# Acceptance tolerance of the iterated chunk scan, plus a clean-up of the scan's engine loops and semaphore list

A Trainium2 kernel in raw Bass, reviewed for correctness before it was run.

## The reference

~~~python
import numpy as np
import jax
import jax.numpy as jnp
def _softmax(x, axis=-1):
    return jax.nn.softmax(x, axis=axis)
def _gelu(x):
    return jax.nn.gelu(x, approximate=True)
def _silu(x):
    return jax.nn.silu(x)
def _sigmoid(x):
    return jax.nn.sigmoid(x)
def _layernorm(x, axis=-1, eps=1e-05):
    m = jnp.mean(x, axis=axis, keepdims=True)
    v = jnp.var(x, axis=axis, keepdims=True)
    return (x - m) / jnp.sqrt(v + eps)
def _scatter_add(tgt, idx, src, axis=0):
    return tgt.at[idx].add(src)
def _segment_sum(src, seg, n):
    return jax.ops.segment_sum(src, seg, n)
kernel_name = 'mk_macaron_d1_jaxref_r8_1c05da'
def setup_inputs(seed: int=0):
    np.random.seed(seed)
    _w = jnp.asarray
    def _L0_attn_setup():
        import jax, jax.numpy as jnp
        import numpy as np
        LR = 0.001
        def _mlp(params, h):
            W1, b1, W2, b2 = params
            return jax.nn.silu(h @ W1 + b1) @ W2 + b2
        key = jax.random.key(seed)
        ks = jax.random.split(key, 6)
        B, S, D = (8, 256, 128)
        sc = 1.0 / np.sqrt(D)
        x = jax.random.normal(ks[0], (B, S, D), dtype=jnp.float32)
        W_Q = jax.random.normal(ks[1], (D, D), dtype=jnp.float32) * sc
        W_KV = jax.random.normal(ks[2], (D, 2 * D), dtype=jnp.float32) * sc
        W1 = jax.random.normal(ks[3], (D, D), dtype=jnp.float32) * sc
        b1 = jnp.zeros((D,), dtype=jnp.float32)
        W2 = jax.random.normal(ks[4], (D, D), dtype=jnp.float32) * sc
        b2 = jnp.zeros((D,), dtype=jnp.float32)
        return {'x': x, 'W_Q': W_Q, 'W_KV': W_KV, 'W1': W1, 'b1': b1, 'W2': W2, 'b2': b2}
    _L0_attn_in = _L0_attn_setup()
    def _L0_ffn_setup():
        import jax, jax.numpy as jnp
        import numpy as np
        TOP_K = 2
        def _mlp(x, w_fc, w_proj):
            return jnp.square(jax.nn.relu(x @ w_fc.T)) @ w_proj.T
        key = jax.random.key(seed)
        ks = jax.random.split(key, 6)
        B, S, D, E = (4, 256, 128, 8)
        d_ff = 4 * D
        x = jax.random.normal(ks[0], (B, S, D), dtype=jnp.float32)
        router_w = jax.random.normal(ks[1], (E, D), dtype=jnp.float32) * 0.02
        w_fc = jax.random.normal(ks[2], (E, d_ff, D), dtype=jnp.float32) * 0.02
        w_proj = jax.random.normal(ks[3], (E, D, d_ff), dtype=jnp.float32) * 0.02
        shared_fc = jax.random.normal(ks[4], (d_ff, D), dtype=jnp.float32) * 0.02
        shared_proj = jax.random.normal(ks[5], (D, d_ff), dtype=jnp.float32) * 0.02
        return {'x': x, 'router_w': router_w, 'w_fc': w_fc, 'w_proj': w_proj, 'shared_fc': shared_fc, 'shared_proj': shared_proj}
    _L0_ffn_in = _L0_ffn_setup()
    _d = {'L0_attn_x': _L0_attn_in['x'], 'L0_attn_W_Q': _L0_attn_in['W_Q'], 'L0_attn_W_KV': _L0_attn_in['W_KV'], 'L0_attn_W1': _L0_attn_in['W1'], 'L0_attn_b1': _L0_attn_in['b1'], 'L0_attn_W2': _L0_attn_in['W2'], 'L0_attn_b2': _L0_attn_in['b2'], 'L0_ffn_router_w': _L0_ffn_in['router_w'], 'L0_ffn_w_fc': _L0_ffn_in['w_fc'], 'L0_ffn_w_proj': _L0_ffn_in['w_proj'], 'L0_ffn_shared_fc': _L0_ffn_in['shared_fc'], 'L0_ffn_shared_proj': _L0_ffn_in['shared_proj']}
    _x0 = _d['L0_attn_x']
    _d['L0_attn_x'] = jax.random.normal(jax.random.fold_in(jax.random.key(seed), 1), (2, 1024, 128), dtype=_x0.dtype)
    del _x0
    return _d
def reference(L0_attn_x, L0_attn_W_Q, L0_attn_W_KV, L0_attn_W1, L0_attn_b1, L0_attn_W2, L0_attn_b2, L0_ffn_router_w, L0_ffn_w_fc, L0_ffn_w_proj, L0_ffn_shared_fc, L0_ffn_shared_proj):
    def _L0_attn_ref(x, W_Q, W_KV, W1, b1, W2, b2):
        import jax, jax.numpy as jnp
        import numpy as np
        LR = 0.001
        def _mlp(params, h):
            W1, b1, W2, b2 = params
            return jax.nn.silu(h @ W1 + b1) @ W2 + b2
        kv = x @ W_KV
        k, v = jnp.split(kv, 2, axis=-1)
        k = jnp.swapaxes(k, 0, 1)
        v = jnp.swapaxes(v, 0, 1)
        def loss_fn(params, k_t, v_t):
            return jnp.mean((_mlp(params, k_t) - v_t) ** 2)
        def step(params, kvt):
            k_t, v_t = kvt
            g = jax.grad(loss_fn)(params, k_t, v_t)
            new_params = tuple((p - LR * gp for p, gp in zip(params, g)))
            return (new_params, None)
        params, _ = jax.lax.scan(step, (W1, b1, W2, b2), (k, v))
        q = x @ W_Q
        return _mlp(params, q)
    def _L0_ffn_ref(x, router_w, w_fc, w_proj, shared_fc, shared_proj):
        import jax, jax.numpy as jnp
        import numpy as np
        TOP_K = 2
        def _mlp(x, w_fc, w_proj):
            return jnp.square(jax.nn.relu(x @ w_fc.T)) @ w_proj.T
        B, S, D = x.shape
        E = router_w.shape[0]
        T = B * S
        flat = x.reshape(T, D)
        logits = flat @ router_w.T
        probs = jax.nn.softmax(logits.astype(jnp.float32), axis=-1)
        topk_p, topk_i = jax.lax.top_k(probs, TOP_K)
        topk_w = (topk_p / jnp.maximum(topk_p.sum(-1, keepdims=True), 1e-09)).astype(flat.dtype)
        combine = jnp.zeros((T, E), dtype=flat.dtype)
        combine = combine.at[jnp.arange(T)[:, None], topk_i].add(topk_w)
        out = jnp.zeros_like(flat)
        for e in range(E):
            out = out + _mlp(flat, w_fc[e], w_proj[e]) * combine[:, e:e + 1]
        out = out + _mlp(flat, shared_fc, shared_proj)
        return out.reshape(B, S, D)
    x = L0_attn_x
    x = x + 0.5 * _L0_ffn_ref(_layernorm(x, axis=-1), L0_ffn_router_w, L0_ffn_w_fc, L0_ffn_w_proj, L0_ffn_shared_fc, L0_ffn_shared_proj)
    x = x + _L0_attn_ref(_layernorm(x, axis=-1), L0_attn_W_Q, L0_attn_W_KV, L0_attn_W1, L0_attn_b1, L0_attn_W2, L0_attn_b2)
    x = x + 0.5 * _L0_ffn_ref(_layernorm(x, axis=-1), L0_ffn_router_w, L0_ffn_w_fc, L0_ffn_w_proj, L0_ffn_shared_fc, L0_ffn_shared_proj)
    return x
_drawn_inputs = setup_inputs
def setup_inputs(seed=0):
    import zlib
    import numpy as np
    out = dict(_drawn_inputs(seed))
    spreads = {'L0_attn_b1': (0.0, 0.1), 'L0_attn_b2': (0.0, 0.1)}
    factors = {'L0_attn_W_KV': 4.576,
     'L0_ffn_router_w': 3.979,
     'L0_ffn_w_fc': 3.785,
     'L0_ffn_w_proj': 3.454}
    for name, (base, spread) in spreads.items():
        noise = np.random.default_rng([zlib.crc32(name.encode()), seed]).standard_normal(out[name].shape)
        drawn = base * np.exp(spread * noise) if base else spread * noise
        out[name] = jnp.asarray(drawn.astype(out[name].dtype))
    for name, factor in factors.items():
        out[name] = (out[name] * factor).astype(out[name].dtype)
    return out
~~~

## The kernel before

This version passed the check below.

Parts that the change does not touch are left out, as marked.

~~~python
from contextlib import ExitStack
import concourse.bass as bass
from concourse import mybir
ALU = mybir.AluOpType
ACT = mybir.ActivationFunctionType
AX = mybir.AxisListType
F32 = mybir.dt.float32
F32R = mybir.dt.float32r
I32 = mybir.dt.int32
U32 = mybir.dt.uint32
P = 128
B = 2
S = 1024
T = B * S
STEPS = P // B
NBLK = T // P
GRP = 4
NG = NBLK // GRP
COLS = GRP * P
E = 8
TOPK = 2
FJ = 4
NHID = (E + 1) * FJ
BUFS = 3
PAIR = 2
NPAIR = NBLK // PAIR
PCOLS = PAIR * P
PBUFS = 6
PBANKS = 2
PLAG = 5
ITERS = 7
COARSE = 3
PASSES = PAIR * ITERS
FIRST = 4
FILL = 5 * (PASSES - 4)
TOL = 0.0
LR = 1e-3
GRAD = LR * 2.0 / (B * P)
EPS = 1e-5
def mk_macaron(nc, x, wq, wkv, w1, b1, w2, w2t, b2, router, experts, out):
    with ExitStack() as ctx:
        def sb(name, shape, dt=F32):
            return ctx.enter_context(nc.sbuf_tensor(name, shape, dt))
        def psum(name):
            return ctx.enter_context(nc.psum_tensor(name, [P, 512], F32))
        def sem(name):
            return ctx.enter_context(nc.semaphore(name))
        bank = [psum(f"bank{i}") for i in range(8)]
        res = sb("res", [P, NBLK, P])
        ln = sb("ln", [P, NBLK, P])
        ln_t = sb("ln_t", [P, T])
        w_hi = sb("w_hi", [P, E + 1, 2, FJ * P], F32R)
        w_lo = sb("w_lo", [P, E + 1, 2, FJ * P], F32R)
        stage = sb("stage", [P, (E + 1) * 2 * FJ * P])
        router_sb = sb("router_sb", [P, E])
        wq_sb = sb("wq_sb", [P, P])
        wkv_sb = sb("wkv_sb", [P, 2 * P])
        w1_sb = sb("w1_sb", [P, P])
        w2_sb = sb("w2_sb", [P, P])
        w2t_sb = sb("w2t_sb", [P, P])
        b1_sb = sb("b1_sb", [P, 1])
        b2_sb = sb("b2_sb", [P, 1])
        ident = sb("ident", [P, P])
        nmask = sb("nmask", [P, B, STEPS])
        rowmask = sb("rowmask", [P, STEPS])
        iota_e = sb("iota_e", [P, NBLK, E])
        ones = sb("ones", [P, 64])
        stats = sb("stats", [P, NBLK, 6])
        mv = sb("mv", [P, NBLK, 2])
# ... lines 70 to 96 left out
        k_t, v_t = stage[:, 0:T], stage[:, T:2 * T]
        k_rows = stage[:, 2 * T:3 * T].rearrange("p (b d) -> p b d", d=P)
        kk = stage[:, 3 * T:4 * T].rearrange("p (b d) -> p b d", d=P)
        q_out = stage[:, 4 * T:4 * T + 2 * COLS].rearrange("p (b n) -> p b n", n=COLS)
        krow_now = sb("krow_now", [P, P])
        v_now = sb("v_now", [P, P])
        sg = sb("sg", [P, P])
        a_t = sb("a_t", [P, P])
        a_rows = sb("a_rows", [P, P])
        aa = sb("aa", [P, P])
        e_t = sb("e_t", [P, P])
        a_r, a_rows_r, aa_r, e_r, ee_r = (sb(n, [P, P], F32R) for n in ("a_r", "a_rows_r", "aa_r", "e_r", "ee_r"))
        w1_r, w2_r, w2t_r, k_r, kk_r = (sb(n, [P, P], F32R) for n in ("w1_r", "w2_r", "w2t_r", "k_r", "kk_r"))
        ed_rows_r = sb("ed_rows_r", [P, 2, 2, P], F32R)
        ed_rows = sb("ed_rows", [P, 3, 2, P])
        th = sb("th", [P, P])
        slope_rows = sb("slope_rows", [P, P])
        b1_half = sb("b1_half", [P, 1])
        ee = sb("ee", [P, P])
        slope_u = sb("slope_u", [P, P])
        slope = sb("slope", [P, P])
        gap = sb("gap", [P, 2, P])
        gap_sq = sb("gap_sq", [P, 4, P])
        norms_now = sb("norms_now", [P, 4])
        norms = sb("norms", [P, 4])
        nrm = sb("nrm", [1, 4])
        good = sb("good", [1, 2])
        n_good = sb("n_good", [1, 1])
        flag = sb("flag", [1, 1], I32)
        x_in = sem("x_in")
        weights_in = sem("weights_in")
        consts_made = sem("consts_made")
        dve_step = sem("dve_step")
        pool_step = sem("pool_step")
        ln_done = sem("ln_done")
        lnT_done = sem("lnT_done")
        lnT_copied = sem("lnT_copied")
        logits_done = sem("logits_done")
        shifted_done = sem("shifted_done")
        exp_done = sem("exp_done")
        root_done = sem("root_done")
        xs_done = sem("xs_done")
        xsT_done = sem("xsT_done")
        xsT_hi = sem("xsT_hi")
        xsT_lo = sem("xsT_lo")
        hid_mm_done = sem("hid_mm_done")
        relu_done = sem("relu_done")
        sq_done = sem("sq_done")
        hi_done = sem("hi_done")
        lo_even_done = sem("lo_even_done")
        lo_odd_done = sem("lo_odd_done")
        w_in = [sem(f"w_in{k}") for k in range(E + 1)]
        w_hi_done = sem("w_hi_done")
        w_lo_done = sem("w_lo_done")
        out_mm_done = sem("out_mm_done")
        outT_copied = sem("outT_copied")
        out_rows_done = sem("out_rows_done")
        res_done = sem("res_done")
        p_xs_done = sem("p_xs_done")
        p_xsT_done = sem("p_xsT_done")
        p_xsT_hi = sem("p_xsT_hi")
        p_xsT_lo = sem("p_xsT_lo")
        p_hid_mm_done = sem("p_hid_mm_done")
        p_relu_done = sem("p_relu_done")
        p_sq_done = sem("p_sq_done")
        p_hi_done = sem("p_hi_done")
        p_lo_done = sem("p_lo_done")
# ... lines 164 to 182 left out
        h_done = sem("h_done")
        a_done = sem("a_done")
        y_done = sem("y_done")
        athT_done = sem("athT_done")
        arows_done = sem("arows_done")
        aa_mm_done = sem("aa_mm_done")
        aa_done = sem("aa_done")
        e_done = sem("e_done")
        ee_mm_done = sem("ee_mm_done")
        ee_done = sem("ee_done")
        th_done = sem("th_done")
        slope_step = sem("slope_step")
        eT_done = sem("eT_done")
        erows_done = sem("erows_done")
        half_done = sem("half_done")
        slope_done = sem("slope_done")
        da_done = sem("da_done")
        d_done = sem("d_done")
        upd_done = sem("upd_done")
        params_done = sem("params_done")
# ... lines 203 to 230 left out
        def dve_link(dve, ins, at):
            at[0] += 1
            ins.then_inc(dve_step, 1)
            dve.wait_ge(dve_step, at[0])
        def silu_rest(dst, pre, bias, gate):
            return nc.vector.scalar_tensor_tensor(dst, pre, bias, gate, ALU.add, ALU.mult)
        def col(block):
            return bass.ds(block * P, P)
        def rsqrt(dve, at, n):
            X, Y, Z = rs_x[:, 0:n], rs_y[:, 0:n], rs_t[:, 0:n]
            dve_link(dve, nc.vector.tensor_scalar(Z.bitcast(I32), X.bitcast(I32), 1, None, ALU.logical_shift_right), at)
            dve_link(dve, nc.vector.tensor_scalar(Y.bitcast(I32), Z.bitcast(I32), -1.0, float(0x5F3759DF),
                                                  ALU.mult, ALU.add), at)
            for _ in range(3):
                dve_link(dve, nc.vector.tensor_tensor(Z, X, Y, ALU.mult), at)
                dve_link(dve, nc.vector.scalar_tensor_tensor(Z, Z, -0.5, Y, ALU.mult, ALU.mult), at)
                dve_link(dve, nc.vector.scalar_tensor_tensor(Y, Z, 1.5, Y, ALU.add, ALU.mult), at)
        def norm_stats(dve, at, g):
            for b in range(g * GRP, (g + 1) * GRP):
# ... lines 250 to 259 left out
        def normalise(dve, at):
            dve.wait_ge(dve_step, at[0])
            dve_link(dve, nc.vector.tensor_scalar(rs_x[:, 0:NBLK], mv[:, :, 1], EPS, None, ALU.add), at)
            rsqrt(dve, at, NBLK)
            for b in range(NBLK):
                nc.vector.tensor_scalar(ln[:, b, :], res[:, b, :], mv[:, b, 0:1], rs_y[:, b:b + 1],
                                        ALU.subtract, ALU.mult).then_inc(ln_done, 1)
        def route(dve, at, f):
# ... lines 268 to 274 left out
            dve.wait_ge(exp_done, f + 1)
            dve_link(dve, nc.vector.tensor_reduce(stat1[:], probs[:], AX.X, ALU.add), at)
            dve_link(dve, nc.vector.reciprocal(stat2[:], stat1[:]), at)
            dve_link(dve, nc.vector.tensor_tensor(probs[:], probs[:], stat2[:].unsqueeze(2).to_broadcast(n3),
# ... lines 279 to 285 left out
            dve_link(dve, nc.vector.tensor_copy(topif[:], topi[:]), at)
            dve_link(dve, nc.vector.tensor_tensor(stat1[:], top[:, :, 0], top[:, :, 1], ALU.add), at)
            dve_link(dve, nc.vector.tensor_scalar(stat1[:], stat1[:], 1e-9, None, ALU.max), at)
            dve_link(dve, nc.vector.reciprocal(stat2[:], stat1[:]), at)
# ... lines 290 to 300 left out
            dve_link(dve, last, at)
            nc.vector.tensor_tensor(root[:, :, 1:], comb[:], pick[:], ALU.add).then_inc(root_done, 1)
        def add_out_rows(dve, u, g):
            dve.wait_ge(out_rows_done, u + 2)
            r = res[:].rearrange("p b d -> p (b d)")[:, bass.ds(g * COLS, COLS)]
            return nc.vector.tensor_tensor(r, r, bank[5][:], ALU.add).then_inc(res_done, 1)
        def split_matmul(out_ap, w_h, w_l, x_h, x_l, start, stop):
            nc.tensor.matmul(out_ap, w_h, x_h, start=start, stop=False)
# ... lines 309 to 380 left out
        def act_ffn(act, f):
# ... lines 382 to 388 left out
            for g in range(NG):
                n = f * NG + g
                act.wait_ge(lnT_done, n + 1)
                nc.scalar.copy(ln_t[:, g * COLS:(g + 1) * COLS], bank[g % 2][:]).then_inc(lnT_copied, 1)
            if f == 0:
                split_weights(range(5, E + 1))
# ... lines 395 to 399 left out
        def act_ffn_group(act, g, first, last):
            n0 = g * NHID
            def transposed(k):
                act.wait_ge(xsT_done, g * (E + 1) + (k + 1 + 2))
                nc.scalar.copy(xs_hi[:, xs_buf(k), :], bank[4][:]).then_inc(xsT_hi, 1)
            def squared(m):
                act.wait_ge(relu_done, n0 + (m + 1 + BUFS))
# ... lines 407 to 471 left out
        def act_fill(act, n, slots):
            def transposed(k):
                act.wait_ge(p_xsT_done, n * (E + 1) + (k + 1 + 2))
                nc.scalar.copy(xs_hi[:, k % 2, 0:PCOLS], bank[7][:, 0:PCOLS]).then_inc(p_xsT_hi, 1)
            def squared(m):
                act.wait_ge(p_relu_done, n * NHID + (m + 1 + PBANKS))
# ... lines 478 to 482 left out
            for m in hidden_of(slots):
# ... lines 484 to 492 left out
                if j == 0 and k < E:
                    transposed(k + 1)
        def dve_fill(dve, n, slots):
            def rest_of_transposed(k):
                dve.wait_ge(p_xsT_hi, n * (E + 1) + (k + 1))
# ... lines 498 to 528 left out
        def act_next(act, n, part):
# ... lines 530 to 533 left out
            elif part == "ln":
                act.wait_ge(ln1T_done, n + 1)
                nc.scalar.copy(ln_t[:, cols], bank[7][:, 0:PCOLS]).then_inc(ln1T_copied, 1)
            elif part == "k":
                act.wait_ge(kv_mm_done, 2 * n + 1)
                nc.scalar.copy(k_new[:], bank[4][:, 0:PCOLS]).then_inc(kcol_done, 1)
            elif part == "k_rows":
                nc.scalar.copy(k_rows[:, bass.ds(n * PAIR, PAIR), :].rearrange("p b d -> p (b d)"),
# ... lines 542 to 568 left out
        NORM_STEPS = 15
        PARAMS_AHEAD = 4
        def dve_next(dve, n, part):
            X, Y, Z = rs_x[:, 0:PAIR], rs_y[:, 0:PAIR], rs_t[:, 0:PAIR]
# ... lines 573 to 578 left out
            if part == "res":
                dve.wait_ge(p_out_rows_done, n + 1)
                rows = res[:].rearrange("p b d -> p (b d)")[:, bass.ds(n * PCOLS, PCOLS)]
                link(nc.vector.tensor_tensor(rows, rows, bank[7][:, 0:PCOLS], ALU.add))
            elif part == "stats":
                for b in range(PAIR):
# ... lines 585 to 591 left out
            elif part == "seed":
                link(nc.vector.tensor_scalar(X, mv[:, 0:PAIR, 1], EPS, None, ALU.add))
                link(nc.vector.tensor_scalar(Z.bitcast(I32), X.bitcast(I32), 1, None, ALU.logical_shift_right))
                link(nc.vector.tensor_scalar(Y.bitcast(I32), Z.bitcast(I32), -1.0, float(0x5F3759DF),
                                             ALU.mult, ALU.add))
            elif part.startswith("newton"):
                link(nc.vector.tensor_tensor(Z, X, Y, ALU.mult))
                link(nc.vector.scalar_tensor_tensor(Z, Z, -0.5, Y, ALU.mult, ALU.mult))
                link(nc.vector.scalar_tensor_tensor(Y, Z, 1.5, Y, ALU.add, ALU.mult))
            elif part == "ln":
                for b in range(PAIR):
# ... lines 603 to 612 left out
            elif part == "kk":
                dve.wait_ge(kk_mm_done, n + 1)
                nc.vector.scalar_tensor_tensor(
                    kk[:, bass.ds(n * PAIR, PAIR), :], bank[4][:, 0:PCOLS].rearrange("p (b d) -> p b d", d=P), 1.0,
                    nmask[:].rearrange("p b t -> p (b t)").unsqueeze(1).to_broadcast([P, PAIR, P]),
                    ALU.add, ALU.mult).then_inc(kk_done, 1)
        QY_BANK = (4, 6, 7, 0)
        def coarse(i):
            return 1 <= i <= COARSE
        def kind(full, rounded, i):
            return rounded if coarse(i) else full
        def buf(i):
            return 2 if i == ITERS - 1 else i % 2
        def mm(out_bank, lhs_t, rhs, start=True, stop=True):
            return nc.tensor.matmul(out_bank[:, 0:P], lhs_t, rhs, start=start, stop=stop)
        mask = nmask[:].rearrange("p b t -> p (b t)")
        W = 2 * FJ * P
        block = ctx.enter_context(nc.Block())
# ... lines 631 to 652 left out
        def _(pool):
# ... lines 654 to 657 left out
            nc.gpsimd.memset(root[:], 1.0)
            nc.gpsimd.memset(ed_rows[:], 0.0)
            pool.sem_inc(p_lo_done, PBUFS)
            nc.gpsimd.memset(ones[:], 1.0).then_inc(consts_made, 1)
# ... lines 662 to 701 left out
                    if j == 0 and k <= E:
                        scale(k, g)
                    elif j == 0 and not last:
                        scale(k - E - 1, g + 1)
            ffn_groups(pool, ffn_group)
        @block.scalar
        def _(act):
            act.sem_inc(relu_done, BUFS)
            act.sem_inc(outT_copied, 1)
            act.sem_inc(p_relu_done, PBANKS)
            act.sem_inc(p_outT_copied, 1)
            act.sem_inc(krows_copied, 1)
            act_ffn(act, 0)
            def scan_pair(b, n):
                def side(t, point):
                    if n is None:
                        u = t - 2
                        if point == "e" and u in range(T // PCOLS):
                            act.wait_ge(q_done, u + 1)
                            nc.scalar.copy(ln_t[:, u * PCOLS:(u + 1) * PCOLS],
                                           bank[4 + u % 2][:, 0:PCOLS]).then_inc(q_copied, 1)
                        return
                    act_fill(act, n, {"a": (), "rows": (5 * t - 1, 5 * t), "slope": (5 * t + 1,),
                                      "e": (5 * t + 2, 5 * t + 3)}[point])
                    for part in {(PASSES - 4, "a"): ("out",), (PASSES - 1, "a"): ("ln",),
                                 (PASSES - 1, "slope"): ("k",)}.get((t, point), ()):
                        act_next(act, n, part)
                for q in range(PAIR):
                    c = b * PAIR + q
                    for i in range(ITERS):
                        n1 = c * ITERS + (i + 1)
                        t = q * ITERS + i
                        act.wait_ge(h_done, n1)
                        nc.scalar.activation(kind(a_t, a_r, i)[:], bank[0][:, 0:P], ACT.Silu, bias=b1_sb[:]).then_inc(a_done, 1)
                        if i == 0:
                            act.wait_ge(half_done, c + 1)
                        nc.scalar.activation(th[:], bank[0][:, 0:P], ACT.Tanh, bias=b1_half[:],
                                             scale=0.5).then_inc(th_done, 1)
                        side(t, "a")
                        if t == 0:
                            act.wait_ge(kT_done, b + 1)
                        act.wait_ge(athT_done, n1)
                        nc.scalar.copy(kind(a_rows, a_rows_r, i)[:], bank[3][:, 0:P]).then_inc(arows_done, 1)
                        side(t, "rows")
                        if t == 0:
                            act_next(act, b, "k_rows")
                        side(t, "slope")
                        if i == 0:
                            act.wait_ge(krows_copied, b + 2)
                            act.wait_ge(upd_done, 5 * c + 1)
                        act.wait_ge(eT_done, n1)
                        if i in (1, ITERS - 1):
                            act.wait_ge(gap_step, 2 * c + 1 + (i > 1))
                        nc.scalar.copy(kind(ed_rows, ed_rows_r, i + 1)[:, buf(i), 0, :], bank[3][:, 2 * P:3 * P]).then_inc(erows_done, 1)
                        if i == 0:
                            nc.scalar.copy(krow_now[:], k_rows[:, bass.ds(c, 1), :].rearrange("p a d -> p (a d)"))\
                              .then_inc(know_done, 1)
                            nc.scalar.copy(w1_r[:], w1_sb[:]).then_inc(round_act, 1)
                            nc.scalar.copy(k_r[:], k_t[:, col(c)]).then_inc(round_act, 1)
                        side(t, "e")
            act_fill(act, 0, range(FILL))
            for part in ("out", "ln", "k"):
                act_next(act, 0, part)
            act.wait_ge(params_in, 16 * 7)
            act.wait_ge(kcol_done, 1)
            nc.scalar.activation(unused[:], k_new[:, 0:1], ACT.Silu)
            with act.Fori(0, NPAIR - 1) as b:
                scan_pair(b, b + 1)
            scan_pair(NPAIR - 1, None)
            act.wait_ge(flag_done, 1)
            ok = act.value_load(flag[0:1, 0:1], min_val=0, max_val=1)
            with act.If(ok == 0):
                act.wait_ge(params_in, 16 * 12)
                with act.Fori(0, NBLK) as c:
                    act.wait_ge(s_upd, c * STEPS + 1)
                    nc.scalar.copy(krow_now[:], k_rows[:, bass.ds(c, 1), :].rearrange("p a d -> p (a d)"))\
                      .then_inc(s_know, 1)
                    with act.Fori(0, STEPS) as t:
                        n1 = c * STEPS + t + 1
                        act.wait_ge(s_h, n1)
                        nc.scalar.activation(sg[:], bank[0][:, 0:P], ACT.Sigmoid, bias=b1_sb[:]).then_inc(s_sg, 1)
                        act.wait_ge(s_aT, n1)
                        nc.scalar.copy(a_rows[:], bank[5][:, 0:P]).then_inc(s_arows, 1)
                        act.wait_ge(s_slopeT, n1)
                        nc.scalar.copy(slope_rows[:], bank[7][:, 0:P]).then_inc(s_sloperows, 1)
                act.wait_ge(s_params, 5 * S + 1)
            for g in range(NG):
                act.wait_ge(qh_done, g + 1)
                nc.scalar.activation(q_hid[g], bank[g][:], ACT.Silu, bias=b1_sb[:]).then_inc(qa_done, 1)
            for g in range(NG):
                act.wait_ge(qy_done, g + 1)
                if g >= 2:
                    act.wait_ge(out_rows_done, g)
                nc.scalar.activation(q_out[:, g % 2, :], bank[QY_BANK[g]][:], ACT.Identity,
                                     bias=b2_sb[:]).then_inc(outT_copied, 1)
            act_ffn(act, 1)
        @block.vector
        def _(dve):
# ... lines 800 to 803 left out
                dve.sem_inc(starts_at_1, 1)
            dve.sem_inc(params_done, PARAMS_AHEAD)
            def update(params, signal):
                for w, sums, count in params:
                    dve.wait_ge(upd_done if signal is params_done else s_upd, count)
                    nc.vector.tensor_tensor(w, w, sums, ALU.subtract).then_inc(signal, 1)
            def half_bias(c):
                dve.wait_ge(params_done, 5 * c + 1)
                nc.vector.tensor_scalar(b1_half[:], b1_sb[:], 0.5, None, ALU.mult).then_inc(half_done, 1)
            def targets(c):
                dve.wait_ge(params_done, 5 * c + 3)
                nc.vector.tensor_scalar(v_now[:], v_t[:, col(c)], b2_sb[:], GRAD, ALU.subtract,
                                        ALU.mult).then_inc(vnow_done, 1)
            def compare(u, parts):
                new, old = ed_rows[:, buf(ITERS - 1)], ed_rows[:, buf(ITERS - 2)]
                for part in parts:
                    if part == 0:
                        nc.vector.tensor_tensor(gap[:], new, old, ALU.subtract).then_inc(gap_step, 1)
                    elif part < 5:
                        k = part - 1
                        x = (new[:, 0], new[:, 1], gap[:, 0, :], gap[:, 1, :])[k]
                        dve.wait_ge(gap_step, 2 * u + 1)
                        ins = nc.vector.tensor_tensor_reduce(gap_sq[:, k, :], x, x, 1.0, 0.0, ALU.mult, ALU.add,
                                                             norms_now[:, k:k + 1])
                        if part == 4:
                            ins.then_inc(gap_step, 1)
                    elif part == 5:
                        dve.wait_ge(gap_step, 2 * u + 2)
                        nc.vector.tensor_tensor(norms[:], norms[:], norms_now[:], ALU.add).then_inc(gap_done, 1)
            def scan_pair(b, n):
                def side(t, point):
                    if n is None:
                        return
                    dve_fill(dve, n, {"start": (5 * t - 2,), "y": (), "d": (5 * t - 1, 5 * t),
                                      "ee": (5 * t + 1, 5 * t + 2)}[point])
                    for part in {(PASSES - 4, "ee"): ("res",), (PASSES - 3, "start"): ("stats",),
                                 (PASSES - 3, "d"): ("aggr",), (PASSES - 3, "ee"): ("seed", "newton0"),
                                 (PASSES - 2, "d"): ("newton1",),
                                 (PASSES - 2, "ee"): ("newton2", "ln"),
                                 (PASSES - 1, "ee"): ("v", "k")}.get((t, point), ()):
                        dve_next(dve, n, part)
                for q in range(PAIR):
                    c = b * PAIR + q
                    for i in range(ITERS):
                        n1 = c * ITERS + (i + 1)
                        t = q * ITERS + i
                        side(t, "start")
                        side(t, "y")
                        if i == 0:
                            dve.wait_ge(vnow_done, c + 1)
                        dve.wait_ge(y_done, n1)
                        nc.vector.scalar_tensor_tensor(kind(e_t, e_r, i)[:], bank[1][:, 0:P], GRAD, v_now[:], ALU.mult,
                                                       ALU.subtract).then_inc(e_done, 1)
                        if i < ITERS - 1:
                            dve.wait_ge(aa_mm_done, c * (ITERS - 1) + (i + 1))
                            nc.vector.scalar_tensor_tensor(kind(aa, aa_r, i + 1)[:], bank[0][:, 0:P], 1.0, mask, ALU.add,
                                                           ALU.mult).then_inc(aa_done, 1)
                        dve.wait_ge(arows_done, n1)
                        rows_now = kind(a_rows, a_rows_r, i)[:].bitcast(F32)
                        nc.vector.scalar_tensor_tensor(slope_u[:], rows_now, 1.0, bank[3][:, P:2 * P], ALU.subtract,
                                                       ALU.mult).then_inc(slope_step, 1)
                        dve.wait_ge(slope_step, n1)
                        nc.vector.scalar_tensor_tensor(slope_rows[:], slope_u[:], 1.0, rows_now, ALU.subtract,
                                                       ALU.subtract).then_inc(slope_done, 1)
                        if t == 0:
                            dve_next(dve, b, "kk")
                        side(t, "d")
                        dve.wait_ge(da_done, n1)
                        dve.wait_ge(slope_done, n1)
                        if i in (1, ITERS - 1):
                            dve.wait_ge(gap_step, 2 * c + 1 + (i > 1))
                        nc.vector.scalar_tensor_tensor(kind(ed_rows, ed_rows_r, i + 1)[:, buf(i), 1, :], bank[2][:, 0:P], -0.5, slope_rows[:],
                                                       ALU.mult, ALU.mult).then_inc(d_done, 1)
                        if i < ITERS - 1:
                            if t == 0:
                                dve.wait_ge(kk_done, b + 1)
                            dve.wait_ge(ee_mm_done, c * (ITERS - 1) + (i + 1))
                            nc.vector.tensor_tensor(kind(ee, ee_r, i + 1)[:], bank[1][:, 0:P], mask, ALU.mult).then_inc(ee_done, 1)
                        if i == 0:
                            nc.vector.tensor_copy(kk_r[:], kk[:, bass.ds(c, 1), :].rearrange("p a d -> p (a d)"))\
                              .then_inc(round_dve, 1)
                            dve.wait_ge(params_done, 5 * c + 4)
                            nc.vector.tensor_copy(w2_r[:], w2_sb[:]).then_inc(round_dve, 1)
                            nc.vector.tensor_copy(w2t_r[:], w2t_sb[:]).then_inc(round_dve, 1)
                        if i < 6:
                            compare(c, (i,))
                        side(t, "ee")
                    more = n is not None or q < PAIR - 1
                    update(((w1_sb[:], bank[0][:, 0:P], 5 * c + 3), (b1_sb[:], bank[0][:, P:P + 1], 5 * c + 3),
                            (w2_sb[:], bank[3][:, 0:P], 5 * c + 5), (b2_sb[:], bank[3][:, P:P + 1], 5 * c + 5)),
                           params_done)
                    if more:
                        half_bias(c + 1)
                    update(((w2t_sb[:], bank[1][:, 0:P], 5 * c + 6),), params_done)
                    if more:
                        if q == PAIR - 1:
                            dve.wait_ge(vcol_done, n + 1)
                        targets(c + 1)
            dve.wait_ge(x_in, 16 * B)
            dve.wait_ge(consts_made, 2 + B)
            for g in range(NG):
                stats_there = norm_stats(dve, at, g)
            for g in range(NG):
                norm_moments(dve, at, g, stats_there)
            normalise(dve, at)
            route(dve, at, 0)
            dve_fill(dve, 0, range(FILL))
            for part in ("res", "stats", "aggr", "seed", "newton0", "newton1", "newton2", "ln", "v", "k"):
                dve_next(dve, 0, part)
            dve.wait_ge(vcol_done, 1)
            dve.wait_ge(params_in, 16 * 7)
# ... lines 915 to 921 left out
            dve_link(dve, nc.vector.tensor_copy(nrm[:], bank[7][0:1, 0:4]), at)
            dve_link(dve, nc.vector.scalar_tensor_tensor(good[:], nrm[:, 0:2], TOL * TOL, nrm[:, 2:4],
                                                         ALU.mult, ALU.is_ge), at)
            dve_link(dve, nc.vector.tensor_tensor(n_good[:], good[:, 0:1], good[:, 1:2], ALU.mult), at)
# ... lines 926 to 929 left out
            with dve.If(ok == 0):
                dve.wait_ge(params_in, 16 * 12)
                with dve.Fori(0, NBLK) as c:
                    with dve.Fori(0, STEPS) as t:
# ... lines 934 to 939 left out
                        dve.wait_ge(s_sg, n + 1)
                        silu_rest(a_t[:], bank[0][:, 0:P], b1_sb[:], sg[:]).then_inc(s_a, 1)
                        dve.wait_ge(s_y, n + 1)
                        nc.vector.scalar_tensor_tensor(e_t[:], bank[1][:, 0:P], GRAD, v_now[:], ALU.mult,
                                                       ALU.subtract).then_inc(s_e, 1)
                        dve.wait_ge(s_a, n + 1)
                        nc.vector.scalar_tensor_tensor(slope_u[:], sg[:], 1.0, a_t[:], ALU.subtract,
                                                       ALU.mult).then_inc(s_step, 1)
                        dve.wait_ge(s_step, 3 * n + 2)
                        nc.vector.tensor_tensor(slope[:], sg[:], slope_u[:], ALU.subtract).then_inc(s_slope, 1)
                        dve.wait_ge(s_eT, n + 1)
                        nc.vector.tensor_scalar(ed_rows[:, 0, 0, :], bank[6][:, 0:P], own, None,
                                                ALU.mult).then_inc(s_ed, 1)
                        dve.wait_ge(s_da, n + 1)
                        dve.wait_ge(s_sloperows, n + 1)
                        nc.vector.tensor_tensor(ed_rows[:, 1, 1, :], bank[2][:, 0:P], slope_rows[:],
                                                ALU.mult).then_inc(s_step, 1)
                        dve.wait_ge(s_step, 3 * n + 3)
                        nc.vector.tensor_scalar(ed_rows[:, 0, 1, :], ed_rows[:, 1, 1, :], own, None,
                                                ALU.mult).then_inc(s_ed, 1)
                        update(((w2_sb[:], bank[3][:, 0:P], n + 2), (w2t_sb[:], bank[4][:, 0:P], n + 2),
                                (b2_sb[:], bank[6][:, 0:1], n + 2), (w1_sb[:], bank[0][:, 0:P], n + 2),
                                (b1_sb[:], bank[5][:, 0:1], n + 2)), s_params)
                dve.wait_ge(s_params, 5 * S + 1)
            for g in range(NG):
# ... lines 965 to 1003 left out
        def _(pe):
# ... lines 1005 to 1017 left out
            def scan_pair(b, n):
                def side(t, *slots):
                    if n is None:
                        if slots[0] == 3 and t - 2 in range(T // PCOLS):
# ... lines 1022 to 1027 left out
                for q in range(PAIR):
                    c = b * PAIR + q
                    for i in range(ITERS):
                        n1 = c * ITERS + (i + 1)
                        t = q * ITERS + i
                        old = buf(i - 1)
                        if i == 0:
                            pe.wait_ge(params_done, 5 * c + 1)
# ... lines 1036 to 1038 left out
                        else:
                            pe.wait_ge(aa_done, c * (ITERS - 1) + i)
                            if i == 1:
                                pe.wait_ge(round_act, 2 * c + 2)
# ... lines 1043 to 1045 left out
                            else:
                                mm(bank[0], w1_sb[:], k_t[:, col(c)], stop=False)
                            pe.wait_ge(d_done, c * ITERS + i)
                            if t == 1:
                                pe.wait_ge(kk_done, b + 1)
                            kk_now = kk_r[:] if coarse(i) else kk[:, bass.ds(c, 1), :].rearrange("p a d -> p (a d)")
                            mm(bank[0], kind(ed_rows, ed_rows_r, i)[:, old, 1, :], kk_now,
                               start=False).then_inc(h_done, 1)
                            pe.wait_ge(ee_done, c * (ITERS - 1) + i)
                            pe.wait_ge(erows_done, c * ITERS + i)
                            mm(bank[1], kind(ed_rows, ed_rows_r, i)[:, old, 0, :], kind(aa, aa_r, i)[:], stop=False)
                        side(t, 0)
                        pe.wait_ge(a_done, n1)
                        if i == 0:
                            pe.wait_ge(params_done, 5 * c + 4)
                        a_now, e_now = kind(a_t, a_r, i)[:], kind(e_t, e_r, i)[:]
                        if i == 1:
                            pe.wait_ge(round_dve, 3 * c + 3)
                        mm(bank[1], kind(w2_sb, w2_r, i)[:], a_now, start=(i == 0)).then_inc(y_done, 1)
                        nc.tensor.transpose(bank[3][:, 0:P], a_now.bitcast(F32), ident[:])
                        pe.wait_ge(th_done, n1)
# ... lines 1067 to 1074 left out
                        pe.wait_ge(e_done, n1)
                        mm(bank[2], e_now, kind(w2t_sb, w2t_r, i)[:], start=(i == 0)).then_inc(da_done, 1)
                        if i < ITERS - 1:
                            mm(bank[1], e_now, e_now).then_inc(ee_mm_done, 1)
# ... lines 1079 to 1086 left out
                    pe.wait_ge(know_done, c + 1)
                    pe.wait_ge(d_done, (c + 1) * ITERS)
                    mm(bank[0], krow_now[:], d_last).then_inc(upd_done, 1)
                    nc.tensor.matmul(bank[0][:, P:P + 1], d_last, ones[:, 0:1], start=True, stop=True)\
                      .then_inc(upd_done, 1)
                    pe.wait_ge(erows_done, (c + 1) * ITERS)
                    mm(bank[3], a_rows[:], e_last).then_inc(upd_done, 1)
                    nc.tensor.matmul(bank[3][:, P:P + 1], e_last, ones[:, 0:1], start=True, stop=True)\
# ... lines 1095 to 1112 left out
            with pe.If(ok == 0):
                pe.wait_ge(params_in, 16 * 12)
                with pe.Fori(0, NBLK) as c:
                    with pe.Fori(0, STEPS) as t:
# ... lines 1117 to 1120 left out
                        pe.wait_ge(s_a, n + 1)
                        mm(bank[1], w2_sb[:], a_t[:]).then_inc(s_y, 1)
                        nc.tensor.transpose(bank[5][:, 0:P], a_t[:], ident[:]).then_inc(s_aT, 1)
                        pe.wait_ge(s_e, n + 1)
                        mm(bank[2], e_t[:], w2t_sb[:]).then_inc(s_da, 1)
# ... lines 1126 to 1149 left out
def kernel(**inputs):
# ... lines 1151 to 1171 left out
    args = {n: nc.dram_tensor(n, v.shape, mybir.dt.from_np(v.dtype), kind="ExternalInput").ap()
            for n, v in arrays.items()}
    out = nc.dram_tensor("out", (B, S, P), F32, kind="ExternalOutput").ap()
# ... lines 1175 to 1178 left out
~~~

## The change

The attention layer's 1024 sequential gradient steps are solved in 16 chunks of 64 steps by seven fixed-point passes. A step-by-step fallback runs when the last two passes differ too much. This version sets the relative tolerance of that test to 3e-5, so that a converged scan is kept and the serial loop is skipped. It also drops a semaphore and a filler call that do no work, and wraps long lines.

~~~diff
--- before.py
+++ after.py
@@ -32,9 +32,9 @@
 COARSE = 3
 PASSES = PAIR * ITERS
 FIRST = 4
 FILL = 5 * (PASSES - 4)
-TOL = 0.0
+TOL = 3e-5
 LR = 1e-3
 GRAD = LR * 2.0 / (B * P)
 EPS = 1e-5
 def mk_macaron(nc, x, wq, wkv, w1, b1, w2, w2t, b2, router, experts, out):
@@ -126,9 +126,8 @@
         x_in = sem("x_in")
         weights_in = sem("weights_in")
         consts_made = sem("consts_made")
         dve_step = sem("dve_step")
-        pool_step = sem("pool_step")
         ln_done = sem("ln_done")
         lnT_done = sem("lnT_done")
         lnT_copied = sem("lnT_copied")
         logits_done = sem("logits_done")
@@ -731,9 +730,10 @@
                     for i in range(ITERS):
                         n1 = c * ITERS + (i + 1)
                         t = q * ITERS + i
                         act.wait_ge(h_done, n1)
-                        nc.scalar.activation(kind(a_t, a_r, i)[:], bank[0][:, 0:P], ACT.Silu, bias=b1_sb[:]).then_inc(a_done, 1)
+                        nc.scalar.activation(kind(a_t, a_r, i)[:], bank[0][:, 0:P], ACT.Silu,
+                                             bias=b1_sb[:]).then_inc(a_done, 1)
                         if i == 0:
                             act.wait_ge(half_done, c + 1)
                         nc.scalar.activation(th[:], bank[0][:, 0:P], ACT.Tanh, bias=b1_half[:],
                                              scale=0.5).then_inc(th_done, 1)
@@ -751,9 +751,10 @@
                             act.wait_ge(upd_done, 5 * c + 1)
                         act.wait_ge(eT_done, n1)
                         if i in (1, ITERS - 1):
                             act.wait_ge(gap_step, 2 * c + 1 + (i > 1))
-                        nc.scalar.copy(kind(ed_rows, ed_rows_r, i + 1)[:, buf(i), 0, :], bank[3][:, 2 * P:3 * P]).then_inc(erows_done, 1)
+                        nc.scalar.copy(kind(ed_rows, ed_rows_r, i + 1)[:, buf(i), 0, :],
+                                       bank[3][:, 2 * P:3 * P]).then_inc(erows_done, 1)
                         if i == 0:
                             nc.scalar.copy(krow_now[:], k_rows[:, bass.ds(c, 1), :].rearrange("p a d -> p (a d)"))\
                               .then_inc(know_done, 1)
                             nc.scalar.copy(w1_r[:], w1_sb[:]).then_inc(round_act, 1)
@@ -833,9 +834,9 @@
             def scan_pair(b, n):
                 def side(t, point):
                     if n is None:
                         return
-                    dve_fill(dve, n, {"start": (5 * t - 2,), "y": (), "d": (5 * t - 1, 5 * t),
+                    dve_fill(dve, n, {"start": (5 * t - 2,), "d": (5 * t - 1, 5 * t),
                                       "ee": (5 * t + 1, 5 * t + 2)}[point])
                     for part in {(PASSES - 4, "ee"): ("res",), (PASSES - 3, "start"): ("stats",),
                                  (PASSES - 3, "d"): ("aggr",), (PASSES - 3, "ee"): ("seed", "newton0"),
                                  (PASSES - 2, "d"): ("newton1",),
@@ -847,18 +848,17 @@
                     for i in range(ITERS):
                         n1 = c * ITERS + (i + 1)
                         t = q * ITERS + i
                         side(t, "start")
-                        side(t, "y")
                         if i == 0:
                             dve.wait_ge(vnow_done, c + 1)
                         dve.wait_ge(y_done, n1)
                         nc.vector.scalar_tensor_tensor(kind(e_t, e_r, i)[:], bank[1][:, 0:P], GRAD, v_now[:], ALU.mult,
                                                        ALU.subtract).then_inc(e_done, 1)
                         if i < ITERS - 1:
                             dve.wait_ge(aa_mm_done, c * (ITERS - 1) + (i + 1))
-                            nc.vector.scalar_tensor_tensor(kind(aa, aa_r, i + 1)[:], bank[0][:, 0:P], 1.0, mask, ALU.add,
-                                                           ALU.mult).then_inc(aa_done, 1)
+                            nc.vector.scalar_tensor_tensor(kind(aa, aa_r, i + 1)[:], bank[0][:, 0:P], 1.0, mask,
+                                                           ALU.add, ALU.mult).then_inc(aa_done, 1)
                         dve.wait_ge(arows_done, n1)
                         rows_now = kind(a_rows, a_rows_r, i)[:].bitcast(F32)
                         nc.vector.scalar_tensor_tensor(slope_u[:], rows_now, 1.0, bank[3][:, P:2 * P], ALU.subtract,
                                                        ALU.mult).then_inc(slope_step, 1)
@@ -871,15 +871,17 @@
                         dve.wait_ge(da_done, n1)
                         dve.wait_ge(slope_done, n1)
                         if i in (1, ITERS - 1):
                             dve.wait_ge(gap_step, 2 * c + 1 + (i > 1))
-                        nc.vector.scalar_tensor_tensor(kind(ed_rows, ed_rows_r, i + 1)[:, buf(i), 1, :], bank[2][:, 0:P], -0.5, slope_rows[:],
-                                                       ALU.mult, ALU.mult).then_inc(d_done, 1)
+                        nc.vector.scalar_tensor_tensor(kind(ed_rows, ed_rows_r, i + 1)[:, buf(i), 1, :],
+                                                       bank[2][:, 0:P], -0.5, slope_rows[:], ALU.mult,
+                                                       ALU.mult).then_inc(d_done, 1)
                         if i < ITERS - 1:
                             if t == 0:
                                 dve.wait_ge(kk_done, b + 1)
                             dve.wait_ge(ee_mm_done, c * (ITERS - 1) + (i + 1))
-                            nc.vector.tensor_tensor(kind(ee, ee_r, i + 1)[:], bank[1][:, 0:P], mask, ALU.mult).then_inc(ee_done, 1)
+                            nc.vector.tensor_tensor(kind(ee, ee_r, i + 1)[:], bank[1][:, 0:P], mask,
+                                                    ALU.mult).then_inc(ee_done, 1)
                         if i == 0:
                             nc.vector.tensor_copy(kk_r[:], kk[:, bass.ds(c, 1), :].rearrange("p a d -> p (a d)"))\
                               .then_inc(round_dve, 1)
                             dve.wait_ge(params_done, 5 * c + 4)
~~~

## The check

The check is the build for the chip, then a run in the instruction-level simulator with its race detector on. The run must end, and the outputs must be finite and agree with the reference within bounds. The ways it can end:

A. it passes
B. a data race: two accesses to the same memory (SBUF, PSUM or DRAM) that nothing orders, a PSUM bank conflict among them
C. a semaphore race: a wait that different increments can meet, or an increment or clear that is not ordered with a wait and can change what the wait sees
D. deadlock or hang: instructions wait on each other for ever, whether the build finds the cycle, the simulator stops, or the run times out
E. NaN or inf turns up in an output or on the way
F. wrong values: finite, but they differ from the reference by more than the check allows
G. a read of memory that was never written or still holds another tile's data, or an access out of bounds
H. the build refuses the kernel: no space, an operand or instruction that the hardware rules do not allow, or a check of the builder such as low-precision accumulation
I. the chip stops the program with an error

## The review, before the run

**Which path runs.** This is the one change of behaviour. The test is `nrm[:, 0:2], TOL * TOL, nrm[:, 2:4], ALU.mult, ALU.is_ge`. At `TOL = 0.0` it asks for a squared gap of exactly zero, so the earlier version almost surely always ran the serial loop under `If(ok == 0)`. Now the factor is 9e-10, and the scan's own parameters can reach the output. If the test fails, the serial path that passed before runs again. The new exposure is therefore the kept scan result.

**Convergence.** `GRAD` is 1e-3·2/256 = 7.8e-6. With k of standard deviation about 4.6, silu activations average about 1.8, so a·a' is about 400 and the coupling per pair is about 3e-3. Over 128 masked columns the operator is about 0.4 and strictly causal, so six corrections leave roughly 0.4^6/720, about 6e-6. Passes 1 to 3 use F32R. Passes 4 to 6 are full fp32, and the test compares passes 5 and 6 (`buf(5)` = 1, `buf(6)` = 2, both in `ed_rows`). Acceptance is plausible, and the remaining error is below the gap. For top-2 routing in the second FFN, the smallest margin over 2048 tokens should be around 1e-4, well above that error.

**Scan mathematics.**
- `slope_rows` = (a−1)·th − 1 − a, times −0.5, gives 0.5(1 + a + th − a·th), which is silu' with th = tanh(h/2).
- `e` = GRAD·y − (v−b2)·GRAD is the right error.
- The updates `krow_now`ᵀ`d_last` and `a_rows`ᵀ`e_last`, and the `ones` sums, have the right orientation.
- Pass 6 is not coarse, so `a_rows` and `ed_rows[:, 2]` are the full-precision buffers.

**The test's buffers.** Chunk c compares chunk c−1. The gap read of slots 1 and 2 precedes their reuse through `gap_step` 2c+1 at pass 1 and 2c+2 at pass 6. At c = 0 the inputs are the zeros of `memset(ed_rows[:], 0.0)`.

**Ordering when the fallback is skipped.**
- ACT waits `flag_done`, and DVE computes the flag after all updates of `w1_sb`, `b1_sb`, `w2_sb`, `b2_sb` and `w2t_sb` in its own in-order stream. `b1_sb` and `b2_sb` are therefore final when the q activations read them.
- The q matmuls reuse banks 0 to 3. The last DVE reads of banks 0, 1 and 3 are those updates, and bank 2 was read before `d_done`. All lie before the flag.
- Bank 7 is copied to `nrm` before the flag, and only later serves as `QY_BANK[2]`.
- ACT's q copies end at t = 9 of the last pair, before later handshakes with PE.
- The `s_*` waits, including `s_params, 5 * S + 1`, and the waits for `params_in` 16·12 sit inside the `If` bodies. Nothing visible outside needs them.
- PE's final wait for the parameters is in lines not shown.

**Removed filler call.** Point `"y"` mapped to `()` and has no entry in the `dve_next` table. The remaining points cover 5t−2, then 5t−1 and 5t, then 5t+1 and 5t+2, which is contiguous over t = 0..13. No slot is lost. The only three `side` calls left in DVE's `scan_pair` use keys still in the dictionary. ACT's table is separate and keeps its own keys.

**Removed `pool_step`.** No visible line uses it. A use in the omitted Pool code would be a NameError at build. This is the only build risk, and the removal looks like dead-name pruning.

**Wrapped lines.** The four rewrapped activation and copy calls on ACT and DVE, and the `aa` and `ee` lines, keep the same operands, order and `then_inc`.

**Counts.** `upd_done` starts one ahead. Waits of 5c+3, 5c+5 and 5c+6 match two, two and one increments per chunk, and none changed. `outT_copied`, `qh_done` and `qa_done` do not depend on the branch.

**Uninitialised reads and NaN.** No buffer loses a writer. A NaN in the norms would make `is_ge` false and select the fallback, unless it ends the run first as E.

**Least trusted place.** The accepted path from the flag to the q matmuls deserves least trust, because the earlier version's check most likely never ran it and part of PE's side is not shown.

Chances: A 88%, B 3%, C 1%, D 1%, E 0.5%, F 3%, G 0.5%, H 2.5%, I 0.5%.

Forecast: A

## The result

The version passed the check.

## Which parts matter

Each of these was run through the same check:

- the change without its part at lines 130 to 735 (from `pool_step = sem("pool_step")`) of the kernel before: passed the check
- the change without its part at lines 755 to 755 (from `nc.scalar.copy(kind(ed_rows, ed_rows_r, i + 1)[:, buf(i), 0, :], bank[`) of the kernel before: passed the check
- the change without its part at lines 875 to 881 (from `nc.vector.scalar_tensor_tensor(kind(ed_rows, ed_rows_r, i + 1)[:, buf(`) of the kernel before: passed the check

## Why

**What the runs decide.** The whole change passed, and so did three versions with one part undone:
- `pool_step` together with the rewrapped Silu call on ACT;
- the rewrapped copy into `ed_rows` on ACT;
- the rewrapped `d` and `ee` instructions on DVE.

Those parts are neutral to the check. No run undoes the tolerance alone or the `"y"` removal alone. The kernel before, with `TOL = 0.0` and the `"y"` call, also passed.

**The tolerance.** The test is `nrm[:, 0:2], TOL * TOL, nrm[:, 2:4], ALU.mult, ALU.is_ge`. `compare` puts the sums of squares of the newest rows in columns 0 and 1, and those of the gap in columns 2 and 3. Squaring `TOL` is therefore right: 9e-10 on squares is 3e-5 on norms. A bare `TOL` there would accept a relative gap of about 5.5e-3 (not run). At zero the test needs a gap of exactly zero.

A rejection should cost only time, because the serial loop follows. An acceptance relies on the last pass, which is not coarse (`1 <= i <= COARSE`, with `COARSE = 3`), so its rows are full fp32. A rough estimate from the input scales, which leaves out the term through `kk`, puts the last correction near 6e-6 relative, below the bound.

**The rows being compared.** `buf(6)` is 2 and `buf(5)` is 1. In chunk c, `compare(c, (0,))` runs in pass 0 and raises `gap_step` to 2c+1. Part 4 runs in pass 4 and raises it to 2c+2. Both writers wait through `gap_step, 2 * c + 1 + (i > 1)` in passes 1 and 6. Slot 2 of `ed_rows` is rewritten only in pass 6. Slot 1 is next written in pass 3, since passes 0 to 2 write `ed_rows_r`. The old values therefore outlive their readers. Waiting for 2c+1 in pass 6 would take away this wait's order between parts 1 and 2, which read `new`, and the overwrite of slot 2, and leave it to DVE's in-order stream and the chain through `e_done` (not run).

**Skipping the serial loop.** The visible waits on the loop's semaphores, `act.wait_ge(s_params, 5 * S + 1)` and its DVE twin among them, lie inside the `If` bodies. The waits for `params_in, 16 * 12` do too. One of the `s_params` waits moved out one level would block its engine whenever the scan is kept (not run).

After the branch, ACT reads `b1_sb` and `b2_sb`. DVE updated both earlier in its in-order stream than the work behind the flag, and ACT waits on `flag_done`. The last DVE reads of banks 0, 1 and 3 shown before the flag belong to the same run of parameter updates.

**The removed filler call.** `"y"` mapped to `()` and named no entry in the DVE part table. The other points give 5t−2, then 5t−1 and 5t, then 5t+1 and 5t+2. That is five consecutive slots per pass with no hole at the next t. The three remaining calls use `"start"`, `"d"` and `"ee"`. Dropping the key but keeping the call would raise a KeyError at build (not run).

**`pool_step`.** The build succeeded without it, so no statement executed there uses the name.

**What stays open.** No output shows which branch the simulator took. If the scan was rejected, the pass says nothing about the values or the ordering of the accepted path. The tail comparison for the last chunk and PE's wait before the q matmuls are in lines left out. The error bounds of the check are not printed.

## On a chip

The branch depends on a small relative gap, and the Trainium skill's "ScalarE: Activation LUTs" says activations come from approximating tables with per-function error budgets. That a chip would take the other branch or keep slightly different scan values than the simulator is not shown. That a different choice would matter to the output rests on nothing shown.

## The review in hindsight

The forecast was right. The deciding step was to treat the tolerance as the only change of behaviour, with rejection covered: "If the test fails, the serial path that passed before runs again." It then checked precision, buffers and semaphores on the accepted path.

Some steps were weaker than they read. "A NaN in the norms would make `is_ge` false" has no support in anything shown. The contraction estimate counts the a·a' coupling and leaves out the term through `kk`. The routing margin "around 1e-4" is a guess. None of these changes the letter, but acceptance was argued, not established, and the pass does not establish it either.

One count is off: "four rewrapped activation and copy calls" apart from `aa` and `ee`. The diff rewraps three others: the Silu call, the ACT copy into `ed_rows`, and the DVE instruction that writes `d`.

## What to carry to other kernels

When a constant decides between a fast path and a fallback, check each path by itself: the direction and units of the test, the values it compares, and every wait that only one branch satisfies. A pass is no evidence for the fast path unless the run shows that it took that path. For clean-up edits in the same change, confirm that removed keys and names have no remaining use and that operand order survives rewrapping.
